# A change to a kernel

A Trainium2 kernel in Tile for eight cores. Each change is traced through the code before it is run; then its result is given, and at the end why.

## The inputs

From the reference program:

~~~python
kernel_name = 'mk_adaln_ffn_d1_seqx_r8_b13512'
~~~

The reference program's inputs, by name, type and shape, before any split over the cores:

~~~text
x: bfloat16 [32, 32, 256]
cond_2048: bfloat16 [32, 256]
L0_cond_coupling: bfloat16 [256, 256]
L0_cond_bias: bfloat16 [256]
L0_ffn_router_w: bfloat16 [256, 32]
L0_ffn_w_gate: bfloat16 [32, 256, 96]
L0_ffn_w_up: bfloat16 [32, 256, 96]
L0_ffn_w_down: bfloat16 [32, 96, 256]
L0_ffn_ws_gate: bfloat16 [256, 512]
L0_ffn_ws_up: bfloat16 [256, 512]
L0_ffn_ws_down: bfloat16 [512, 256]
~~~

## The kernel

This version passes the check below.

~~~python
import concourse.bass as bass
import concourse.tile as tile
from concourse import mybir
from concourse.dve_ops import TENSOR_ADD_SAT, TENSOR_SCALAR_MUL_SAT
F32 = mybir.dt.float32
BF16 = mybir.dt.bfloat16
ALU = mybir.AluOpType
ACT = mybir.ActivationFunctionType
T, NB, H, NJ = 32, 4, 256, 2
DT, EPS, ALPHA, BETA, CLAMP = 0.01, 0.08, 0.7, 0.8, 20.0
SHARD = ("core_a", "core_b", "hbm")
NE, NI, NS = 32, 96, 512
NK = NE * NI // 128
BOUNDS = (0, 8, 16, 24, 32)
def input_shard_spec():
    return {"x": (SHARD, None, None), "cond_2048": (SHARD, None)}
def linear_coefs():
    c = DT * EPS / 2.0
    b = BETA
    keys = ("pi", "Q", "R2", "R3", "R4")
    def comb(*terms):
        return {k: sum(f * v.get(k, 0.0) for f, v in terms) for k in keys}
    pi, Q, R2, R3, R4 = ({k: 1.0} for k in keys)
    p2 = comb((1 - c * b, pi), (c / 200, Q))
    p3 = comb((1, pi), (c / 200, R2), (-c * b, p2))
    p4 = comb((1, pi), (2 * c / 200, R3), (-2 * c * b, p3))
    w = comb((1 / 3, p2), (2 / 3, p3), ((1 - c * b) / 3, p4), (-1 / 3, pi), (c / 200, R4))
    sd2 = comb((-1, pi))
    sd3 = comb((1, Q), (-1, p2))
    sd4 = comb((1 / 3, Q), (-2 / 3, p3))
    sda = comb((1 / 3, R2), (2 / 3, R3), (-2 / 3, p3), (-1 / 3, p4))
    ps = w["R4"]
    w = {k: (v if k == "pi" else v / ps) for k, v in w.items()}
    for r in (sd2, sd3, sd4, sda):
        r["pi"] *= ps
    return dict(sd2=sd2, sd3=sd3, sd4=sd4, sda=sda, w=w), ps
class Feeder:
    def __init__(self):
        self.q = {"pe": [], "act": [], "dve": [], "pool": [], "sp": []}
        self.now = 0
    def add(self, eng, cost, fn, deps=(), front=False):
        item = dict(eng=eng, cost=cost, fn=fn, deps=list(deps), at=None)
        self.q[eng].insert(0 if front else len(self.q[eng]), item)
        return item
    LAG = {"pe": dict(act=8, dve=7, pe=0, pool=8), "act": dict(act=1, dve=4, pe=4, pool=4), "dve": dict(act=2, dve=1, pe=4, pool=2),
           "pool": dict(act=4, dve=4, pe=5, pool=1)}
    def ready(self, item, strict):
        for d in item["deps"]:
            if d["at"] is None or (strict and self.now - d["at"] < self.LAG[d["eng"]][item["eng"]]):
                return False
        return True
    def feed(self, eng, budget, tick=1):
        q = self.q[eng]
        i = 0
        while i < len(q):
            if q[i]["cost"] <= budget and self.ready(q[i], True):
                item = q.pop(i)
                item["fn"]()
                item["at"] = self.now
                budget -= item["cost"]
            elif eng == "pe":
                break
            else:
                i += 1
        self.now += tick
    def drain_one(self, eng):
        q = self.q[eng]
        if q and self.ready(q[0], False):
            item = q.pop(0)
            item["fn"]()
            item["at"] = self.now
            return True
        return False
    def drain(self, engines=("pe", "act", "dve", "pool", "sp")):
        moved = True
        while moved:
            moved = False
            for eng in engines:
                moved = self.drain_one(eng) or moved
        assert len(engines) < 5 or not any(self.q.values()), {k: len(v) for k, v in self.q.items()}
def kernel(tc, ins, outs):
    nc = tc.nc
    out = outs[0]
    x, cond = ins["x"], ins["cond_2048"]
    coup, bias = ins["L0_cond_coupling"], ins["L0_cond_bias"]
    eng = mybir.EngineType
    LC, PS = linear_coefs()
    PLO, PHI = (-CLAMP - ALPHA / BETA) / PS, (CLAMP - ALPHA / BETA) / PS
    with (
        tc.sbuf_pool(name="const", bufs=1) as cp,
        tc.sbuf_pool(name="work", bufs=3) as wp,
        tc.sbuf_pool(name="ffn", bufs=2) as fp,
        tc.tile_pool(name="dram", bufs=2, space=bass.MemoryType.DRAM) as dp,
    ):
        xt = cp.tile([128, H], BF16, name="xt")
        cb = cp.tile([NB, H], BF16, name="cb")
        bb = cp.tile([1, H], BF16, name="bb")
        cr = cp.tile([128, NJ, H], BF16, name="cr")
        nc.sync.dma_start(out=cb[:], in_=cond[:, :])
        nc.scalar.dma_start(out=cr[:], in_=coup[:, :].rearrange("(j m) k -> m j k", m=128))
        nc.sync.dma_start(out=xt[:], in_=x[:, :, :].rearrange("b t h -> t b h"))
        nc.sync.dma_start(out=bb[:], in_=bias[None, :])
        xtl = cp.tile([32, H], BF16, name="xtl")
        xtr = cp.tile([96, H], BF16, name="xtr")
        rwb = cp.tile([128, NJ, NE], BF16, name="rwb")
        wg = cp.tile([128, NJ, NE * NI], BF16, name="wg")
        wu = cp.tile([128, NJ, NE * NI], BF16, name="wu")
        wd = cp.tile([128, NK, H], BF16, name="wd")
        sg_w = cp.tile([128, NJ, NS], BF16, name="sg_w")
        su_w = cp.tile([128, NJ, NS], BF16, name="su_w")
        sd_w = cp.tile([128, 4, H], BF16, name="sd_w")
        nc.sync.dma_start(out=rwb[:], in_=ins["L0_ffn_router_w"][:, :].rearrange("(j p) e -> p j e", p=128))
        nc.sync.dma_start(out=sg_w[:], in_=ins["L0_ffn_ws_gate"][:, :].rearrange("(j p) s -> p j s", p=128))
        nc.sync.dma_start(out=su_w[:], in_=ins["L0_ffn_ws_up"][:, :].rearrange("(j p) s -> p j s", p=128))
        for e0 in (0, 16):
            for w, src in ((wg, "L0_ffn_w_gate"), (wu, "L0_ffn_w_up")):
                for j in range(NJ):
                    nc.sync.dma_start(out=w[:, j, e0 * NI:(e0 + 16) * NI].rearrange("p (e i) -> p e i", i=NI),
                                      in_=ins[src][e0:e0 + 16, j * 128:(j + 1) * 128, :].rearrange("e p i -> p e i"))
        for k0 in (0, NK // 2):
            nc.sync.dma_start(out=wd[:, k0:k0 + NK // 2, :],
                              in_=ins["L0_ffn_w_down"][:, :, :].rearrange("e i h -> (e i) h").rearrange("(k p) h -> p k h", p=128)[:, k0:k0 + NK // 2, :])
        nc.sync.dma_start(out=sd_w[:], in_=ins["L0_ffn_ws_down"][:, :].rearrange("(k p) h -> p k h", p=128))
        for u in range(2):
            nc.sync.dma_start(out=xtl[u * 16:u * 16 + 16, :], in_=x[:, BOUNDS[-2] + u:BOUNDS[-1]:2, :])
        for u in range(6):
            nc.sync.dma_start(out=xtr[u * 16:u * 16 + 16, :], in_=x[:, u:BOUNDS[-2]:6, :])
        CT = cp.tile([128, NJ, H], BF16, name="CT")
        CT23 = cp.tile([128, NJ, H], BF16, name="CT23")
        CT13 = cp.tile([128, NJ, H], BF16, name="CT13")
        ehat = cp.tile([128, T, 3, NJ, NB], F32, name="ehat")
        qtr = cp.tile([128, NJ, BOUNDS[-2] + 1, NB], F32, name="qtr")
        qft = cp.tile([128, NJ, 32], F32, name="qft")
        yT = cp.tile([128, NJ, 96], BF16, name="yT")
        ones = cp.tile([1, 128], BF16, name="ones")
        pb = cp.tile([128, 8], F32, name="pb")
        pb3 = cp.tile([128, 8], F32, name="pb3")
        pi0 = cp.tile([128, 8], F32, name="pi0")
        q0 = cp.tile([128, 8], F32, name="q0")
        warm = cp.tile([128, 1], F32, name="warm")
        ident = cp.tile([128, 128], BF16, name="ident")
        sel = cp.tile([NE, NE * NI], BF16, name="sel")
        cws = [(cp.tile([32, NE], BF16, name=f"cwz{i}"), cp.tile([32, 32], BF16, name=f"cwt{i}")) for i in range(2)]
        q2s = [cp.tile([128, 2, NJ, 128], BF16, name=f"q2{i}") for i in range(3)]
        zer = cp.tile([128, 32], BF16, name="zer")
        Qxs = [cp.tile([128, 8, 4], F32, name=f"Qx{i}") for i in range(2)]
        KF = [cp.tile([128, 8, 4], F32, name=f"KF{i}") for i in range(5)]
        KT = {}
        with tc.psum_pool(name="scan", bufs=1) as sp, tc.manual_schedule(engines={eng.PE, eng.Activation, eng.DVE, eng.Pool}):
            nc.gpsimd.memset(ident[:], 0.0)
            nc.gpsimd.affine_select(out=ident[:], in_=ident[:], compare_op=ALU.not_equal, fill=1.0,
                                    base=0, pattern=[[-1, 128]], channel_multiplier=1)
            nc.vector.memset(warm[:], 0.0)
            nc.scalar.activation(warm[:], warm[:], ACT.Silu)
            nc.vector.memset(zer[:], 0.0)
            nc.vector.memset(ones[:], 1.0)
            for kf, (U, r) in zip(KF, ((200.0, 1.0), (200.0, 1.0), (200.0, 1.0), (200.0 / 3.0, 1.0 / 3.0), (200.0, 2.0 / 3.0))):
                nc.vector.memset(kf[:], 0.0)
                nc.vector.memset(kf[:, :, 0], -r / (3.0 * U ** 3))
                nc.vector.memset(kf[:, :, 2], r / U)
            for qx in Qxs:
                nc.vector.memset(qx[:], 0.0)
            for key, cols in (("pi", ("sd3", "sd4", "sda", "w")), ("Q", ("sd4", "sda", "w"))):
                kt = KT[key] = cp.tile([128, len(cols), 8], F32, name=f"K{key}")
                for i, col in enumerate(cols):
                    nc.vector.memset(kt[:, i, :], LC[col][key])
            for z, _ in cws:
                nc.vector.memset(z[:], 0.0)
            nc.vector.memset(qft[:], 0.0)
            for q2 in q2s:
                nc.vector.memset(q2[:], 0.0)
            R = [[sp.tile([128, 512], F32, name=f"R{i}{b}") for b in range(2)] for i in range(2)]
            for i in range(2):
                for b in range(2):
                    nc.tensor.matmul(R[i][b][:, 0:32], lhsT=ident[:], rhs=zer[:], start=True, stop=True)
            pc = sp.tile([128, 16], BF16, name="lgT")
            for j in range(NJ):
                nc.tensor.transpose(pc[:, j * 4:j * 4 + 4], cb[:, j * 128:(j + 1) * 128], ident[0:4, 0:4])
            nc.vector.tensor_scalar_mul(q0[:], pc[:, 0:8], 200.0)
            T0 = wp.tile([128, 8], BF16, name="Tt")
            nc.scalar.activation(T0[:], q0[:], ACT.Tanh, scale=1.0 / 200.0)
            nc.vector.tensor_scalar(pi0[:], pc[:, 0:8], 1.0 / PS, -ALPHA / BETA / PS, op0=ALU.mult, op1=ALU.add)
            for o in (Qxs[0][:, :, 1:4], R[1][0][:, 0:8], R[1][1][:, 0:32].rearrange("p (e c) -> p e c", c=4)[:, :, 1:4]):
                src = q0[:].unsqueeze(2).broadcast_to((128, 8, 3)) if len(o.shape) == 3 else q0[:]
                nc.vector.tensor_scalar(o, src, 200.0 * CLAMP, -200.0 * CLAMP, op0=ALU.min, op1=ALU.max)
            nc.vector.tensor_scalar(pb[:], pi0[:], LC["sd2"]["pi"], -ALPHA / BETA, op0=ALU.mult, op1=ALU.add)
            nc.vector.tensor_scalar(pb3[:], pi0[:], LC["sd3"]["pi"], -ALPHA / BETA, op0=ALU.mult, op1=ALU.add)
            for jk in range(NJ):
                pT = sp.tile([128, H], BF16, name=f"GU{jk}")
                for jm in range(NJ):
                    nc.tensor.transpose(pT[:, jm * 128:(jm + 1) * 128], cr[:, jm, jk * 128:(jk + 1) * 128], ident[:])
                if jk == 0:
                    nc.vector.tensor_copy(CT[:, jk, :], pT[:])
                else:
                    nc.scalar.copy(CT[:, jk, :], pT[:])
            px = sp.tile([128, NJ, 128], F32, name="O")
            for j in range(NJ):
                nc.tensor.matmul(px[:, j, :], lhsT=xt[:, j * 128:(j + 1) * 128], rhs=ident[:], start=(j == 0), stop=False, skip_group_check=True)
            def add_bias(ta, tb):
                for j in range(NJ):
                    nc.tensor.matmul(px[:, j, ta:tb], lhsT=bb[:, j * 128:(j + 1) * 128], rhs=ones[:, ta:tb], start=False, stop=True, skip_group_check=True)
            add_bias(0, 3 * NB)
            nc.vector.tensor_tensor(KF[0][:, :, 3].rearrange("p (j b) -> p j b", b=NB), px[:, :, 0:NB], pb[:].rearrange("p (j b) -> p j b", b=NB), op=ALU.add)
            def ehat_first(ta, tb, c):
                f = 2.0 / 3.0 if c == 1 else 1.0
                nc.vector.tensor_scalar(ehat[:, ta:tb, c].rearrange("p t j b -> p j t b"),
                                        px[:, :, ta * NB:tb * NB].rearrange("p j (t b) -> p j t b", b=NB), f, -f * ALPHA / BETA, op0=ALU.mult, op1=ALU.add)
            for jk in range(NJ):
                nc.scalar.mul(CT23[:, jk, :], CT[:, jk, :], 2.0 / 3.0)
            fd = Feeder()
            def ehat_item(ta, tb, j):
                def f():
                    nc.vector.tensor_scalar_add(ehat[:, ta:tb, 0, j, :], px[:, j, ta * NB:tb * NB].rearrange("p (t b) -> p t b", b=NB), -ALPHA / BETA)
                return f
            i_x = fd.add("pe", 8, lambda: add_bias(3 * NB, 128))
            i_e = [fd.add("dve", 130, ehat_item(ta, tb, j), [i_x]) for ta, tb in ((3, 10), (10, 18), (18, 25), (25, T)) for j in range(NJ)]
            def ehat_part(ta, tb, c):
                def f():
                    nc.scalar.activation(ehat[:, ta:tb, c], ehat[:, ta:tb, 0], ACT.Copy, scale=2.0 / 3.0 if c == 1 else 1.0)
                return f
            def sel_items(c0, c1):
                fd.add("pool", 1, lambda: nc.gpsimd.memset(sel[:, c0:c1], 1.0))
                for mul, b0 in ((1, 0), (-1, NI - 1)):
                    fd.add("pool", 1, lambda mul=mul, b0=b0: nc.gpsimd.affine_select(
                        out=sel[:, c0:c1], in_=sel[:, c0:c1], compare_op=ALU.is_ge, fill=0.0, base=mul * c0 + b0,
                        pattern=[[mul, c1 - c0]], channel_multiplier=-NI * mul))
            for c0 in range(0, NE * NI, 384):
                sel_items(c0, c0 + 384)
            fd.add("act", 120, lambda: nc.scalar.mul(rwb[:], rwb[:], 0.5))
            for ta, tb in ((3, 7), (7, 12), (12, 17), (17, 22), (22, 27), (27, T)):
                for c in (1, 2):
                    fd.add("act", 240, ehat_part(ta, tb, c), i_e if tb > 25 else i_e[0:2] if tb <= 10 else i_e[0:6])
            def route(NT, rows, lgp, cwz, cwt, tl, late=False):
                st = {}
                def mk(name, shape, dt=F32):
                    st[name] = tl(shape, dt, name)
                    return st[name]
                def r_max():
                    nc.vector.max(mk("m8", [32, 8])[rows, :], lgp()[rows, 0:NE])
                def r_mk():
                    nc.vector.tensor_scalar(mk("mk", [32, NE])[rows, :], lgp()[rows, 0:NE], st["m8"][rows, 3:4], None, op0=ALU.is_ge)
                def r_th():
                    nc.scalar.activation(mk("th", [32, NE])[rows, :], lgp()[rows, 0:NE], ACT.Tanh, bias=st["m8"][rows, 0:1], scale=-1.0)
                def r_dn():
                    nc.vector.tensor_scalar_add(mk("dn", [32, NE])[rows, :], st["th"][rows, :], 1.0)
                def r_dna():
                    nc.scalar.activation(mk("dn", [32, NE])[rows, :], st["th"][rows, :], ACT.Copy, bias=1.0)
                def r_e1():
                    nc.vector.scalar_tensor_tensor(mk("e1", [32, NE])[rows, :], in0=st["th"][rows, :], scalar=-1.0, op0=ALU.add, in1=st["mk"][rows, :], op1=ALU.mult)
                def r_rc(c0=0, c1=NE):
                    rc = mk("rc", [32, NE]) if c0 == 0 else st["rc"]
                    nc.vector.reciprocal(rc[rows, c0:c1], st["dn"][rows, c0:c1])
                def r_rcp(c0):
                    def r_rcq():
                        r_rc(c0, c0 + 8)
                    return r_rcq
                def r_ex():
                    nc.vector.scalar_tensor_tensor(mk("ex", [32, NE])[rows, :], in0=st["th"][rows, :], scalar=-1.0, op0=ALU.add, in1=st["rc"][rows, :], op1=ALU.mult)
                def r_ems():
                    nc.vector.scalar_tensor_tensor(mk("em", [32, NE])[rows, :], in0=lgp()[rows, 0:NE], scalar=st["m8"][rows, 3:4], op0=ALU.is_ge,
                                                   in1=st["ex"][rows, :], op1=ALU.mult, accum_out=mk("ss", [32, 1])[rows, :])
                def r_emu():
                    nc.vector.scalar_tensor_tensor(mk("em", [32, NE])[rows, :], in0=st["e1"][rows, :], scalar=1.0, op0=ALU.mult,
                                                   in1=st["rc"][rows, :], op1=ALU.mult, accum_out=mk("ss", [32, 1])[rows, :])
                def r_cwd():
                    nc.vector.tensor_scalar(cwz[rows, :], st["em"][rows, :], st["rs"][rows, :], None, op0=ALU.mult)
                def r_rs():
                    nc.vector.reciprocal(mk("rs", [32, 1])[rows, :], st["ss"][rows, :])
                def r_cw():
                    nc.scalar.activation(cwz[rows, :], st["em"][rows, :], ACT.Copy, scale=st["rs"][rows, :])
                def r_tr():
                    nc.vector.transpose(cwt[:], cwz[:])
                if late:
                    return [r_max, r_mk, r_th, r_dn, r_e1, r_rc, r_emu, r_rs, r_cwd, r_tr]
                return [("dve", r_max), ("act", r_th), ("act", r_dna), *[("dve", r_rcp(c0)) for c0 in range(0, NE, 8)],
                        ("dve", r_ex), ("dve", r_ems),
                        ("dve", r_rs), ("act", r_cw), ("dve", r_tr)]
            def mm_logits(dst, q2, part):
                for j in range(NJ):
                    nc.tensor.matmul(dst, lhsT=q2[:, part, j, :], rhs=rwb[:, j, :], start=(part == 0 and j == 0), stop=(part == 1 and j == NJ - 1))
            def mm_bcast(dst, cwt, i, NT):
                k = TILES[i][1]
                nc.tensor.matmul(dst, lhsT=sel[:, k * 128:(k + 1) * 128], rhs=cwt[:, 0:NT], start=True, stop=True)
            def mm_gu(G, U, kind, i, cols, qbc):
                for dst, we, ws in ((G, wg, sg_w), (U, wu, su_w)):
                    for j in range(NJ):
                        w = (we if kind == "e" else ws)[:, j, i * 128:(i + 1) * 128]
                        nc.tensor.matmul(dst[:, cols], lhsT=w, rhs=qbc[j], start=(j == 0), stop=(j == NJ - 1))
            TILES = [("s", k) for k in range(4)] + [("e", 3 * g + m) for m in range(3) for g in range(8)]
            def chunk(c):
                t0, t1 = BOUNDS[c], BOUNDS[c + 1]
                NT = (t1 - t0) * NB
                tok = slice(t0 * NB, t1 * NB)
                rows = slice(0, NT)
                q2 = q2s[c % 2]
                qbc = [q2[:, 0, j, 0:NT] for j in range(NJ)]
                qsrc = qtr[:, :, t0 + 1:t1 + 1, :].rearrange("p j t b -> p j (t b)")
                cwz, cwt = cws[c % 2]
                st = {}
                def conv_hi():
                    nc.scalar.activation(q2[:, 0, :, 0:NT], qsrc, ACT.Copy, scale=1.0 / 200.0)
                def conv_lo():
                    nc.vector.scalar_tensor_tensor(q2[:, 1, :, 0:NT], in0=qsrc, scalar=1.0 / 200.0, op0=ALU.mult, in1=q2[:, 0, :, 0:NT], op1=ALU.subtract)
                i_conv = [fd.add("act", 200, conv_hi)]
                i_lo = fd.add("dve", 130, conv_lo, i_conv)
                def logits():
                    st["lg"] = sp.tile([128, 512], F32, name="lgT")
                    for part in range(2):
                        mm_logits(st["lg"][:, 0:NE], q2, part)
                def bcast(m, h):
                    def f():
                        if m % 2 == 0 and h == 0:
                            cbp.append(sp.tile([128, 512], F32, name=("lgT", "GU0")[m // 2]))
                        c0 = m % 2 * 256
                        for k in range(h * 4, h * 4 + 4):
                            mm_bcast(cbp[m // 2][:, c0 + k * NT:c0 + (k + 1) * NT], cwt, 4 + 8 * m + k, NT)
                    return f
                def bevac(m):
                    def f():
                        nc.scalar.copy(cbc[:, m * 8 * NT:(m + 1) * 8 * NT], cbp[m // 2][:, m % 2 * 256:m % 2 * 256 + 8 * NT])
                    return f
                NG = 4
                n = len(TILES) // NG
                groups = [TILES[i * n:(i + 1) * n] for i in range(NG)]
                gs = [{} for _ in range(NG)]
                cbp = []
                cbc = fp.tile([128, NK * NT], BF16, name="cbc")
                hu, hw = (fp.tile([128, len(TILES) * NT], BF16, name=nm) for nm in ("huc", "hwc"))
                def gu(gi, slot):
                    def f():
                        if slot == 0:
                            gs[gi]["GU"] = sp.tile([128, 512], F32, name=f"GU{gi % 2}")
                        mm_gu(gs[gi]["GU"], gs[gi]["GU"][:, 256:512], *groups[gi][slot], slice(slot * NT, (slot + 1) * NT), qbc)
                    return f
                def silu(gi):
                    def f():
                        gs[gi]["sg"] = fp.tile([128, 256], BF16, name="sg", bufs=8)
                        nc.scalar.activation(gs[gi]["sg"][:, 0:n * NT], gs[gi]["GU"][:, 0:n * NT], ACT.Silu)
                    return f
                def cpu(gi):
                    def f():
                        gs[gi]["ub"] = fp.tile([128, 256], BF16, name="ub", bufs=8)
                        nc.scalar.copy(gs[gi]["ub"][:, 0:n * NT], gs[gi]["GU"][:, 256:256 + n * NT])
                    return f
                def mulh(gi):
                    def f():
                        nc.gpsimd.tensor_tensor(hu[:, gi * n * NT:(gi + 1) * n * NT], gs[gi]["sg"][:, 0:n * NT], gs[gi]["ub"][:, 0:n * NT], op=ALU.mult)
                    return f
                def mulc(i0, i1, e):
                    def f():
                        e.tensor_tensor(hw[:, i0 * NT:i1 * NT], hu[:, i0 * NT:i1 * NT], cbc[:, (i0 - 4) * NT:(i1 - 4) * NT], op=ALU.mult)
                    return f
                def down(i0, i1):
                    def f():
                        for i in range(i0, i1):
                            if i == 0:
                                st["O"] = sp.tile([128, NJ, NT], F32, name="O")
                            kind, k = TILES[i]
                            w, h = (wd, hw) if kind == "e" else (sd_w, hu)
                            for j in range(NJ):
                                nc.tensor.matmul(st["O"][:, j, :], lhsT=w[:, k, j * 128:(j + 1) * 128], rhs=h[:, i * NT:(i + 1) * NT],
                                                 start=(i == 0 and j == 0), stop=(i == len(TILES) - 1), skip_group_check=True)
                    return f
                ig0 = [fd.add("pe", 4, gu(0, s_), i_conv) for s_ in range(3)]
                p = fd.add("pe", 4, logits, [i_lo])
                ig0 += [fd.add("pe", 4, gu(0, s_), i_conv) for s_ in range(3, n)]
                for e_, r in route(NT, rows, lambda: st["lg"], cwz, cwt, lambda sh, dt, nm: fp.tile(sh, dt, name=nm)):
                    p = fd.add(e_, dict(dve=dict(r_rs=80, r_ems=165, r_max=105, r_tr=105, r_ex=105, r_rcq=120)[r.__name__] if e_ == "dve" else 0, act=150, pool=1)[e_], r, [p])
                i_cw = p
                su = []
                for gi in range(NG):
                    ig = ig0 if gi == 0 else [fd.add("pe", 4, gu(gi, s_), i_conv + (su[gi - 2] if gi >= 2 else [])) for s_ in range(n)]
                    su.append([fd.add("act", 50 + 27 * NT * n // 32, silu(gi), ig), fd.add("act", 50 + 27 * NT * n // 32, cpu(gi), ig)])
                i_h = [fd.add("pool", 2, mulh(gi), su[gi]) for gi in range(NG)]
                for i0 in (0, 2):
                    fd.add("pe", 4, down(i0, i0 + 2), i_h[0:1])
                i_b = [fd.add("act", 270, bevac(m), [fd.add("pe", 4, bcast(m, h), [i_cw] + su[2]) for h in range(2)]) for m in range(3)]
                for i0 in range(4, len(TILES), 4):
                    e_ = "dve" if i0 % 8 == 4 else "pool"
                    i_w = fd.add(e_, 140 if e_ == "dve" else 2, mulc(i0, i0 + 4, nc.vector if e_ == "dve" else nc.gpsimd),
                                 [i_b[(i0 - 4) // 8], i_h[i0 // n], i_h[(i0 + 3) // n]])
                    for i1 in (i0, i0 + 2):
                        p = fd.add("pe", 4, down(i1, i1 + 2), [i_w])
                def evac(ta, tb):
                    def f():
                        nc.scalar.copy(yT[:].rearrange("p j (u b v) -> p j u b v", b=NB, v=4)[:, :, ta % 6:ta % 6 + tb - ta, :, ta // 6],
                                       st["O"][:, :, (ta - t0) * NB:(tb - t0) * NB].rearrange("p j (u b) -> p j u b", b=NB))
                    return f
                cut = (t0 // 6 + 1) * 6
                for ta, tb in ((t0, cut), (cut, t1)):
                    fd.add("act", 150, evac(ta, tb), [p])
            def A(i):
                return R[i][0][:, 0:8]
            def Dx(i):
                return R[i][1][:, 0:32].rearrange("p (e c) -> p e c", c=4)
            def qslot(t):
                if t <= BOUNDS[-2]:
                    return qtr[:, :, t, :]
                u = t - 1 - BOUNDS[-2]
                c = u % 2 * 16 + u // 2
                return qft[:, :, c:c + 13:4]
            def v3(ap):
                return ap.rearrange("p (j b) -> p j b", b=NB)
            def x3(ap):
                return ap.unsqueeze(2).broadcast_to((128, ap.shape[1], 3))
            def mmT(i, b, Tt, W, lo=0, hi=4):
                for jm, jk in ((0, 0), (1, 0), (0, 1), (1, 1))[lo:hi]:
                    rhs = Tt[:, jk * 4:jk * 4 + 4]
                    o = A(i)[:, jm * 4:jm * 4 + 4] if b == 0 else Dx(i)[:, jm * 4:jm * 4 + 4, 1:4]
                    nc.tensor.matmul(o, lhsT=W[:, jk, jm * 128:(jm + 1) * 128], rhs=rhs if b == 0 else x3(rhs),
                                     start=False, stop=True, skip_group_check=True)
            def mmF(i, b, Fx):
                F = Fx[:, :, 3]
                nc.tensor.matmul(A(i) if b == 0 else Dx(i)[:, :, 1:4], lhsT=ident[:], rhs=F if b == 0 else x3(F),
                                 start=False, stop=True, skip_group_check=True)
            def passes(i, Tt, Fx, W, first, m):
                mmT(i, first, Tt, W)
                mmT(i, 1 - first, Tt, W, 0, m)
                mmF(i, first, Fx)
                mmT(i, 1 - first, Tt, W, m, 4)
                mmF(i, 1 - first, Fx)
            def stt(o, in0, sc, in1):
                nc.vector.scalar_tensor_tensor(o, in0=in0, scalar=sc, op0=ALU.mult, in1=in1, op1=ALU.add)
            def clip(o, src):
                nc.vector.tensor_scalar(o, src, 200.0 * CLAMP, -200.0 * CLAMP, op0=ALU.min, op1=ALU.max)
            def seeds(i, src, sc, add):
                for b in (0, 1):
                    if b == 0:
                        stt(A(i), src[:, :, 1], sc, add)
                    else:
                        stt(Dx(i)[:, :, 1:4], src[:, :, 1:4], sc, x3(add))
            def tanh(src, U):
                Tt = wp.tile([128, 8], BF16, name="Tt")
                nc.scalar.activation(Tt[:], src, ACT.Tanh, scale=1.0 / U)
                return Tt
            def cubic(src, kf):
                Fx = wp.tile([128, 8, 4], BF16, name="Fx")
                nc.vector.tensor_tensor_scan(Fx[:].rearrange("p e c -> p (e c)"), src.rearrange("p e c -> p (e c)"),
                                             kf[:].rearrange("p e c -> p (e c)"), 0.0, ALU.mult, ALU.add)
                return Fx
            def w8(name):
                return wp.tile([128, 8], F32, name=name)
            def l0(t, pi):
                m = wp.tile([128, 4, 8], F32, name="L0")
                nc.gpsimd.tensor_tensor(m[:], KT["pi"][:], pi.unsqueeze(1).broadcast_to((128, 4, 8)), op=ALU.mult)
                nc.gpsimd.tensor_tensor(m[:, 0:3, :], m[:, 0:3, :], ehat[:, t].rearrange("p c j b -> p c (j b)"), op=ALU.add)
                return m
            def e1(t):
                return ehat[:, t, 0].rearrange("p j b -> p (j b)")
            L0 = wp.tile([128, 3, 8], F32, name="L0")
            mQ = wp.tile([128, 3, 8], F32, name="mQ")
            L1 = wp.tile([128, 3, 8], F32, name="L1")
            S3 = wp.tile([128, 8], F32, name="S3")
            nc.gpsimd.tensor_tensor(L0[:], KT["pi"][:, 1:4, :], pi0[:].unsqueeze(1).broadcast_to((128, 3, 8)), op=ALU.mult)
            nc.gpsimd.tensor_tensor(mQ[:], KT["Q"][:], Qxs[0][:, :, 1].unsqueeze(1).broadcast_to((128, 3, 8)), op=ALU.mult)
            nc.gpsimd.tensor_tensor(L1[:], mQ[:], L0[:], op=ALU.add)
            nc.vector.tensor_tensor(v3(S3[:]), px[:, :, 0:NB], v3(pb3[:]), op=ALU.add)
            F1 = cubic(Qxs[0][:], KF[0])
            for c in range(1, 3):
                ehat_first(0, 1, c)
            for t in range(T):
                T1 = T0 if t == 0 else tanh(A(0), 200.0)
                Qx = Qxs[t % 2]
                Q = Qx[:, :, 1]
                if t > 0:
                    q = Dx(0)[:, :, 1:4]
                    clip(Qx[:, :, 1:4], q)
                    clip(A(1), q[:, :, 0])
                    clip(Dx(1)[:, :, 1:4], q)
                    F1 = cubic(Qx[:], KF[t % 2])
                if t > 0:
                    nc.scalar.copy(qslot(t), v3(Q))
                fd.feed("act", 400 if t else 0)
                if t == T - 1:
                    q2t = q2s[2]
                    i_hi = fd.add("act", 100, lambda: nc.scalar.activation(q2t[:, 0, :, 0:32], qft[:], ACT.Copy, scale=1.0 / 200.0), front=True)
                    fd.add("dve", 140, lambda: nc.vector.scalar_tensor_tensor(
                        q2t[:, 1, :, 0:32], in0=qft[:], scalar=1.0 / 200.0, op0=ALU.mult, in1=q2t[:, 0, :, 0:32], op1=ALU.subtract), [i_hi], front=True)
                if t in BOUNDS[1:-1]:
                    chunk(BOUNDS.index(t) - 1)
                if t > 0:
                    mQ = wp.tile([128, 3, 8], F32, name="mQ")
                    nc.vector.tensor_tensor(mQ[:], KT["Q"][:], Q.unsqueeze(1).broadcast_to((128, 3, 8)), op=ALU.mult)
                seeds(0, Qx, LC["sd3"]["Q"], S3[:] if t == 0 else L0[:, 0, :])
                if t > 0:
                    L1 = wp.tile([128, 3, 8], F32, name="L1")
                    nc.vector.tensor_tensor(L1[:], mQ[:], L0[:, 1:4, :], op=ALU.add)
                else:
                    nc.vector.tensor_tensor(L1[:, 0:2, :], L1[:, 0:2, :], ehat[:, 0, 1:3].rearrange("p c j b -> p c (j b)"), op=ALU.add)
                fd.feed("dve", 80 if t else 0)
                fd.feed("pool", 2)
                passes(1, T1, F1, CT, 0, 2)
                fd.feed("pe", 12 if t else 0)
                T2 = tanh(A(1), 200.0)
                if t == 0:
                    nc.scalar.mul(CT13[:, 0, :], CT[:, 0, :], 1.0 / 3.0)
                fd.feed("act", 500 if t else 0)
                F2 = cubic(Dx(1), KF[2])
                L2 = [w8(f"L2{i}") for i in range(2)]
                stt(L2[0][:], Dx(1)[:, :, 1], LC["sda"]["R2"], L1[:, 1, :])
                stt(L2[1][:], Dx(1)[:, :, 1], LC["w"]["R2"], L1[:, 2, :])
                stt(A(1), A(1), LC["sd4"]["R2"], L1[:, 0, :])
                stt(Dx(1)[:, :, 1:4], Dx(1)[:, :, 1:4], LC["sd4"]["R2"], x3(L1[:, 0, :]))
                fd.feed("dve", 120, 2)
                if t == 0:
                    for c in range(3):
                        ehat_first(1, 3, c)
                passes(0, T2, F2, CT, 0, 1)
                fd.feed("pe", 11 if t else 0)
                fd.feed("pool", 2, 0)
                T3 = tanh(A(0), 200.0)
                if t == 0:
                    nc.scalar.mul(CT13[:, 1, :], CT[:, 1, :], 1.0 / 3.0)
                fd.feed("act", 500 if t else 0)
                F3 = cubic(Dx(0), KF[4])
                R3 = Dx(0)
                w3 = w8("w3")
                stt(w3[:], Dx(0)[:, :, 1], LC["w"]["R3"], L2[1][:])
                stt(A(0), A(0), LC["sda"]["R3"], L2[0][:])
                stt(Dx(0)[:, :, 1:4], R3[:, :, 1:4], LC["sda"]["R3"], x3(L2[0][:]))
                fd.feed("dve", 165, 2)
                passes(1, T3, F3, CT23, 0, 1)
                fd.feed("pe", 4 if t % 8 >= 6 else 0)
                mmT(0, 0, T3, CT23)
                mmT(0, 1, T3, CT23)
                mmF(0, 1, F3)
                fd.feed("pool", 1, 0)
                T4 = tanh(A(1), 200.0 / 3.0)
                fd.feed("act", 500)
                F4 = cubic(Dx(1), KF[3])
                if t < T - 1:
                    pn = w8("pn")
                    nc.vector.custom_op(TENSOR_ADD_SAT, out=pn[:], in0=Dx(1)[:, :, 1], in1=w3[:], s0=PHI, s1=PLO)
                    fd.feed("dve", 165)
                    stt(KF[(t + 1) % 2][:, :, 3], pn[:], LC["sd2"]["pi"], e1(t + 1))
                    L0 = l0(t + 1, pn[:])
                mmT(0, 1, T4, CT13)
                mmF(0, 0, F3)
                mmF(0, 1, F4)
                mmT(0, 0, T4, CT13)
                mmF(0, 0, F4)
                fd.feed("pe", 13)
            t0 = BOUNDS[-2]
            NT = (T - t0) * NB
            rows = slice(0, NT)
            q2 = q2s[2]
            last = slice(NT - 13, NT, 4)
            D0 = v3(Dx(0)[:, :, 1])
            nc.vector.custom_op(TENSOR_SCALAR_MUL_SAT, out=q2[:, 0, :, last], in0=D0, s0=1.0 / 200.0, s1=1.0, imm2=CLAMP)
            nc.vector.custom_op(TENSOR_SCALAR_MUL_SAT, out=qft[:, :, last], in0=D0, s0=1.0 / 200.0, s1=1.0, imm2=CLAMP)
            nc.vector.tensor_tensor(q2[:, 1, :, last], qft[:, :, last], q2[:, 0, :, last], op=ALU.subtract)
            print("left", {k: len(v) for k, v in fd.q.items()})
            fd.drain(("act", "dve", "pool"))
            print("left", {k: len(v) for k, v in fd.q.items()})
            qbc = [q2[:, 0, j, 0:NT] for j in range(NJ)]
            GR = (0, 12, 22, 28)
            hu, hw = (cp.tile([128, len(TILES) * NT], BF16, name=nm) for nm in ("hu", "hw"))
            def bank(name):
                return sp.tile([128, 512], F32, name=name)
            def tail_gu(G, U, i0, i1):
                for i in range(i0, i1):
                    mm_gu(G, U, *TILES[i], slice((i - i0) * NT, (i - i0 + 1) * NT), qbc)
            def tail_sg(G, i0, i1):
                sg = fp.tile([128, 512], BF16, name="sgl")
                nc.scalar.activation(sg[:, 0:(i1 - i0) * NT], G[:, 0:(i1 - i0) * NT], ACT.Silu)
                return sg
            def tail_u(U, i0, i1):
                ub = fp.tile([128, 512], BF16, name="ubl")
                nc.scalar.copy(ub[:, 0:(i1 - i0) * NT], U[:, 0:(i1 - i0) * NT])
                return ub
            def tail_h(sg, U, i0, i1):
                nc.vector.tensor_tensor(hu[:, i0 * NT:i1 * NT], sg[:, 0:(i1 - i0) * NT], U[:, 0:(i1 - i0) * NT], op=ALU.mult)
            def tail_bc(B, i0, i1):
                for i in range(i0, i1):
                    mm_bcast(B[:, (i - i0) * NT:(i - i0 + 1) * NT], cwt, i, NT)
            def tail_w(B, i0, i1, b0):
                nc.vector.tensor_tensor(hw[:, i0 * NT:i1 * NT], hu[:, i0 * NT:i1 * NT], B[:, (i0 - b0) * NT:(i1 - b0) * NT], op=ALU.mult)
            def tail_down(dst, i0, i1):
                for i in range(i0, i1):
                    w, h = (wd, hw) if TILES[i][0] == "e" else (sd_w, hu)
                    for j in range(NJ):
                        nc.tensor.matmul(dst[:, j * NT:(j + 1) * NT], lhsT=w[:, TILES[i][1], j * 128:(j + 1) * 128], rhs=h[:, i * NT:(i + 1) * NT],
                                         start=(i == 0 and j == 0), stop=True, skip_group_check=True)
            lg = bank("lgT")
            for part in range(2):
                mm_logits(lg[:, 0:NE], q2, part)
            cwz, cwt = cws[1]
            for r in route(NT, rows, lambda: lg, cwz, cwt, lambda sh, dt, nm: fp.tile(sh, dt, name=nm), late=True):
                r()
            (G0, U0), (G1, U1) = R
            tail_gu(G0, U0, *GR[0:2])
            sg0 = tail_sg(G0, *GR[0:2])
            ub0 = tail_u(U0, *GR[0:2])
            tail_h(sg0, ub0, *GR[0:2])
            tail_gu(G1, U1, *GR[1:3])
            sg1 = tail_sg(G1, *GR[1:3])
            ub1 = tail_u(U1, *GR[1:3])
            G2, U2 = bank("GU0"), bank("GU1")
            tail_gu(G2, U2, *GR[2:4])
            sg2 = tail_sg(G2, *GR[2:4])
            B0, B1, B2 = bank("lgT"), G0, U0
            tail_bc(B0, 4, 12)
            tail_bc(B1, 12, 20)
            tail_bc(B2, 20, 28)
            fd.drain()
            tail_w(B0, 4, 12, 4)
            tail_h(sg1, ub1, *GR[1:3])
            tail_w(B1, 12, 20, 12)
            tail_h(sg2, U2, *GR[2:4])
            tail_w(B2, 20, 22, 20)
            tail_w(B2, 22, 28, 20)
            O, Z = G1, G2
            tail_down(O, 0, 4)
            NTE = BOUNDS[-2] * NB
            res1 = cp.tile([128, H], BF16, name="res1")
            po = U1[:].bitcast(BF16)
            for j in range(NJ):
                nc.tensor.transpose(po[0:NTE, j * 128:(j + 1) * 128], yT[:, j, :], ident[:])
            nc.vector.tensor_tensor(res1[0:NTE, :], po[0:NTE, 0:H], xtr[:], op=ALU.add)
            tail_down(O, 4, 22)
            yr = cp.tile([128, NJ * NT], BF16, name="yr")
            nc.scalar.copy(yr[:], O[:, 0:NJ * NT])
            nc.tensor.matmul(Z[0:NT, 0:H], lhsT=ident[0:NT, 0:NT], rhs=xtl[:], start=True, stop=False, skip_group_check=True)
            for i in range(22, 28):
                nc.tensor.matmul(Z[0:NT, 0:H], lhsT=hw[:, i * NT:(i + 1) * NT], rhs=wd[:, TILES[i][1], :], start=False, stop=True, skip_group_check=True)
            for j in range(NJ):
                nc.tensor.matmul(Z[0:NT, j * 128:(j + 1) * 128], lhsT=yr[:, j * NT:(j + 1) * NT], rhs=ident[:], start=False, stop=True, skip_group_check=True)
            res2 = cp.tile([32, H], BF16, name="res2")
            nc.vector.tensor_copy(res2[:, 0:128], Z[0:NT, 0:128])
            nc.scalar.copy(res2[:, 128:H], Z[0:NT, 128:H])
        every1 = cp.tile([128, 6 * H], BF16, name="every1")
        every2 = cp.tile([128, 2 * H], BF16, name="every2")
        for every, src, u, dst in ((every1, res1[0:NTE, :], 6, out[:, 0:t0, :]), (every2, res2[:], 2, out[:, t0:T, :])):
            with tc.collective(replica_groups=[list(range(8))], shared_outs=[every[:]], sems=1) as cc:
                (recv,) = cc.sems
                inc = cc.remote_dma_broadcast_einops(every[:], src, remote_sem=recv, repeat="R (u p) f -> S (R p) (u f)", sizes=dict(u=u))
                cc.wait_inc(recv, inc, acquire=[every[:]])
            nc.sync.dma_start(out=dst.rearrange("r (v u) h -> r v (u h)", u=u), in_=every[:])
~~~

## The check

Each version is built for the chip and then run in the instruction-level simulator with its race detector on. The run must end, and the outputs must be finite and agree with the reference within bounds. A version can fail by a data race, a semaphore race, a deadlock, NaN or inf, wrong values, a read of memory that it has not written, or a refusal by the build. The simulator fills memory that was never written with NaN and refuses most reads of bytes that still belong to an earlier tile. Tile gives a tile its slot at its first write; tiles of one tag take their slots in the order in which the code first writes them, while other ready work may be reordered; a deadlock over slots is found when the kernel is built.

## Change 1, to the kernel above

~~~diff
--- before.py
+++ after.py
@@ -139,8 +139,9 @@
         q0 = cp.tile([128, 8], F32, name="q0")
         warm = cp.tile([128, 1], F32, name="warm")
         ident = cp.tile([128, 128], BF16, name="ident")
-        sel = cp.tile([NE, NE * NI], BF16, name="sel")
-        cws = [(cp.tile([32, NE], BF16, name=f"cwz{i}"), cp.tile([32, 32], BF16, name=f"cwt{i}")) for i in range(2)]
+        sel = cp.tile([128, NE * NI], BF16, name="sel")
+        one = cp.tile([128, 192], BF16, name="one")
+        cws = [(cp.tile([32, NE], BF16, name=f"cwz{i}"), cp.tile([128, 32], BF16, name=f"cwt{i}")) for i in range(2)]
         q2s = [cp.tile([128, 2, NJ, 128], BF16, name=f"q2{i}") for i in range(3)]
         zer = cp.tile([128, 32], BF16, name="zer")
         Qxs = [cp.tile([128, 8, 4], F32, name=f"Qx{i}") for i in range(2)]
@@ -164,8 +165,9 @@
                 kt = KT[key] = cp.tile([128, len(cols), 8], F32, name=f"K{key}")
                 for i, col in enumerate(cols):
                     nc.vector.memset(kt[:, i, :], LC[col][key])
-            for z, _ in cws:
+            for z, zt in cws:
                 nc.vector.memset(z[:], 0.0)
+                nc.vector.memset(zt[:], 0.0)
             nc.vector.memset(qft[:], 0.0)
             for q2 in q2s:
                 nc.vector.memset(q2[:], 0.0)
@@ -218,14 +220,13 @@
                 def f():
                     nc.scalar.activation(ehat[:, ta:tb, c], ehat[:, ta:tb, 0], ACT.Copy, scale=2.0 / 3.0 if c == 1 else 1.0)
                 return f
-            def sel_items(c0, c1):
-                fd.add("pool", 1, lambda: nc.gpsimd.memset(sel[:, c0:c1], 1.0))
-                for mul, b0 in ((1, 0), (-1, NI - 1)):
-                    fd.add("pool", 1, lambda mul=mul, b0=b0: nc.gpsimd.affine_select(
-                        out=sel[:, c0:c1], in_=sel[:, c0:c1], compare_op=ALU.is_ge, fill=0.0, base=mul * c0 + b0,
-                        pattern=[[mul, c1 - c0]], channel_multiplier=-NI * mul))
-            for c0 in range(0, NE * NI, 384):
-                sel_items(c0, c0 + 384)
+            def sel_item(c0, c1, mul, b0, src):
+                fd.add("pool", 1, lambda: nc.gpsimd.affine_select(out=sel[:, c0:c1], in_=src, compare_op=ALU.is_ge, fill=0.0, base=mul * c0 + b0,
+                                                                  pattern=[[mul, c1 - c0]], channel_multiplier=-NI * mul))
+            fd.add("pool", 1, lambda: nc.gpsimd.memset(one[:], 1.0))
+            for c0 in range(0, NE * NI, 192):
+                sel_item(c0, c0 + 192, 1, 0, one[:])
+                sel_item(c0, c0 + 192, -1, NI - 1, sel[:, c0:c0 + 192])
             fd.add("act", 120, lambda: nc.scalar.mul(rwb[:], rwb[:], 0.5))
             for ta, tb in ((3, 7), (7, 12), (12, 17), (17, 22), (22, 27), (27, T)):
                 for c in (1, 2):
@@ -269,7 +270,7 @@
                 def r_cw():
                     nc.scalar.activation(cwz[rows, :], st["em"][rows, :], ACT.Copy, scale=st["rs"][rows, :])
                 def r_tr():
-                    nc.vector.transpose(cwt[:], cwz[:])
+                    nc.vector.transpose(cwt[0:32, :], cwz[:])
                 if late:
                     return [r_max, r_mk, r_th, r_dn, r_e1, r_rc, r_emu, r_rs, r_cwd, r_tr]
                 return [("dve", r_max), ("act", r_th), ("act", r_dna), *[("dve", r_rcp(c0)) for c0 in range(0, NE, 8)],
@@ -606,18 +607,18 @@
             tail_w(B0, 4, 12, 4)
             tail_h(sg1, ub1, *GR[1:3])
             tail_w(B1, 12, 20, 12)
+            NTE = BOUNDS[-2] * NB
+            res1 = cp.tile([128, H], BF16, name="res1")
+            po = U1[:].bitcast(BF16)
             tail_h(sg2, U2, *GR[2:4])
             tail_w(B2, 20, 22, 20)
             tail_w(B2, 22, 28, 20)
+            nc.vector.tensor_tensor(res1[0:NTE, :], po[0:NTE, 0:H], xtr[:], op=ALU.add)
             O, Z = G1, G2
-            tail_down(O, 0, 4)
-            NTE = BOUNDS[-2] * NB
-            res1 = cp.tile([128, H], BF16, name="res1")
-            po = U1[:].bitcast(BF16)
+            tail_down(O, 0, 12)
             for j in range(NJ):
                 nc.tensor.transpose(po[0:NTE, j * 128:(j + 1) * 128], yT[:, j, :], ident[:])
-            nc.vector.tensor_tensor(res1[0:NTE, :], po[0:NTE, 0:H], xtr[:], op=ALU.add)
-            tail_down(O, 4, 22)
+            tail_down(O, 12, 22)
             yr = cp.tile([128, NJ * NT], BF16, name="yr")
             nc.scalar.copy(yr[:], O[:, 0:NJ * NT])
             nc.tensor.matmul(Z[0:NT, 0:H], lhsT=ident[0:NT, 0:NT], rhs=xtl[:], start=True, stop=False, skip_group_check=True)
~~~

### Trace

1. The hunks in order.
   - Hunk 1: `sel` grows from [32, 3072] to [128, 3072] BF16; new `one` [128, 192] BF16; each `cwt` grows from [32, 32] to [128, 32].
   - Hunk 2: `nc.vector.memset(zt[:], 0.0)` for both `cwt` tiles.
   - Hunk 3: `sel` is built in 16 blocks of 192 columns, each by two `affine_select`s, the first reading `one`, the second in place.
   - Hunk 4: `r_tr` writes `cwt[0:32, :]`.
   - Hunk 5: in the tail, `res1`, `po` and the DVE add that reads `po` move up; `tail_down(O, 0, 12)` replaces `0, 4`, then the transposes into `po`, then `tail_down(O, 12, 22)`.

2. Space for hunk 1. A tile with fewer partitions still reserves its bytes on all 128, so `sel` stays at 6144 bytes per partition and `cwt` at 64. The growth is `one`, 384 bytes. Growth is small; the sum is skipped.

3. Is `sel` right on the 128 rows? Row p, column c is kept where c - 96p >= 0 and -c + 95 + 96p >= 0. For the first block, c0=0: base 0, pattern [[1,192]], multiplier -96; rows 0 and 1 keep columns 0..95 and 96..191. For c0=192: base 192; then base -192+95, pattern -1, multiplier 96; rows 2 and 3 hold the ones. For the last, c0=2880: 2880-96p >= 0 gives p <= 30 at the first column; rows 30 and 31 hold the ones. Rows 32..127 begin at column 3072, outside, so all are 0. `fill=0.0` on the first pass writes zero where the test fails, and the in-place second pass keeps the rest. Values agree with the old construction on rows 0..31.

4. Queue of the Feeder. `fd.add("pool", 1, lambda: nc.gpsimd.memset(one[:], 1.0))` is first on the pool queue. The items have no deps, and `feed` for pool takes every item that fits, from i=0, so order is kept. `sel_item` takes its c0, c1, mul, b0 and src as function arguments, so the lambda binds them per call; no late binding. Count: 33 items against 24 before. Pool feeds per trip are budget 2, 2, 1, thus 5 items; 33 items finish in about 7 trips. `chunk` is first called at t=8, and its broadcast is later still. At t=0 `fd.feed("pool", 2)` also runs. So `sel` is emitted before any `mm_bcast`. If it were late, the read would come before the write; 7 < 8 closes that.

5. The matmul operands in `mm_bcast`: `lhsT=sel[:, k*128:(k+1)*128]` is [128,128]; `rhs=cwt[:, 0:NT]` is [128, 32]. Contraction is 128 on both. Rows 32..127 of `cwt` are written by the memset of hunk 2, `for z, zt in cws`, before the loop, and no later line writes them; `r_tr` writes `cwt[0:32, :]`, 32x32, from `cwz` 32x32, both BF16. Products there are 0 times 0. The broadcast is finite and unchanged. `mm_bcast` in the tail uses `cws[1]`, also zeroed. Hunk 4 closes.

6. Pool to Pool across SBUF: the second `affine_select` reads the partitions each core wrote itself, and Tile orders the dependency in any case.

7. Hunk 5. Text order after the change on DVE: `tail_h(sg2...)`, two `tail_w`, then `nc.vector.tensor_tensor(res1[0:NTE, :], po[0:NTE, 0:H], xtr[:], op=ALU.add)`. Only afterwards do the lines `nc.tensor.transpose(po[0:NTE, j * 128:(j + 1) * 128], yT[:, j, :], ident[:])` appear. Is there some other earlier writer of `po`? In the new text `po = U1[:].bitcast(BF16)` is a plain alias and the transposes stand once, below `tail_down(O, 0, 12)`.

8. What does the add read, then? Tile takes dependencies from the tracing order, so the add is a reader of whatever U1 holds at that point, and the transposes become a later writer that must wait for it. U1 is `R[1][1]`. Its last writers before the add: `tail_gu(G1, U1, *GR[1:3])`, covering 10 tiles of NT=32, columns 0..319, F32, on all 128 partitions. `po[0:96, 0:256]` in BF16 is the first 512 bytes, that is F32 columns 0..127 of U1: tiles 12 to 15 of the up projection. These bytes are written, so the read is not of unwritten memory, and U1 is not released: `R` is a single tile held throughout, and the bitcast is of the same tile.

9. The value: each F32 up-projection word is read as two BF16s. The high half is the truncated projection value; the low half is 16 mantissa bits read as a BF16. The latter are nearly random: sign, an 8-bit exponent and 7 mantissa bits. `res1` should be `yT` transposed plus `xtr`; it becomes these halves plus `xtr`.

10. Would NaN or inf be met first? A low half with exponent field all ones occurs with probability near 1/256 for well-spread mantissas. `res1` has 96 x 256 = 24576 elements, half of them low halves, 12288; about 48 of them would be NaN or inf patterns. Are the low mantissa bits well spread? U1 is an F32 accumulation of 256 BF16 by BF16 products over two passes; the sums carry full mantissas, since each product has up to 16 significant bits and terms differ in exponent. So the low 16 bits are well spread. The output of `tensor_tensor` is BF16; NaN plus finite stays NaN, and huge patterns such as exponent 254 stay finite. NaN is thus expected in `res1`, which goes out through `every1` to `out[:, 0:t0, :]`.

11. Is that read a race? U1 matmuls on PE precede the add, and `tail_u(U1...)` on ACT also reads U1 by an earlier line; the semaphores are generated by Tile from tracked accesses, and the scheduler serializes same-bank pairs of engines. The bitcast view still names the same tile. The following transposes wait as a write after read. No race, and no cycle: the add does not need the transposes.

12. The rest of hunk 5: `tail_down(O, 0, 12)` reads `hw` tiles 4..11, written by `tail_w(B0, 4, 12, 4)`, and `hu` tiles 0..3. O is G1, read by `tail_sg` earlier; the `start=True` at i=0 is still the first. `tail_down(O, 12, 22)` reads `hw` 12..21, from two `tail_w`s. The sums are unchanged. The transposes then write a `po` which nobody reads.

13. Weighing. The first fault is the DVE add traced before the transposes that were to feed it; it is certain on every schedule. `res1` carries reinterpreted F32 words, with dozens of NaN or inf patterns expected among 12288 low halves, seen at the add or in the output. Wrong finite values would be the finding only if the low halves never had an all-ones exponent, which is improbable at this count. The forecast is failure by NaN or inf, wrong values second.

Verdict before the run: it produces NaN or inf (chance of passing: 2 in 100).

### Result

The version produced NaN or inf.

~~~text
concourse.bass_interp.WorkerFailure: Worker process crashed during simulation: 1 (exit code 1), 2 (exit code 1), 3 (exit code 1), 4 (exit code 1), 5 (exit code 1), 6 (exit code 1), 7 (exit code 1), 8 (exit code 1)
Worker 1 raised bass_rust.NonfiniteError: R11_225 has 41 nan elements, 0.16682942708333331%
(The other workers' errors are in this exception's `raised`, and on stderr.)
~~~

## Trying a fix

Steps 7 to 10 found it: the add reads `po` before the transposes. The 41 nan elements are 0.1668% of 24576, the 96 x 256 elements of `po[0:NTE, 0:H]` or `res1[0:NTE, :]`; which one `R11_225` names is not printed. The add must follow both transposes.

~~~diff
--- before.py
+++ after.py
@@ -614,9 +614,9 @@
             tail_w(B2, 20, 22, 20)
             tail_w(B2, 22, 28, 20)
-            nc.vector.tensor_tensor(res1[0:NTE, :], po[0:NTE, 0:H], xtr[:], op=ALU.add)
             O, Z = G1, G2
             tail_down(O, 0, 12)
             for j in range(NJ):
                 nc.tensor.transpose(po[0:NTE, j * 128:(j + 1) * 128], yT[:, j, :], ident[:])
+            nc.vector.tensor_tensor(res1[0:NTE, :], po[0:NTE, 0:H], xtr[:], op=ALU.add)
             tail_down(O, 12, 22)
             yr = cp.tile([128, NJ * NT], BF16, name="yr")
~~~

Traced after both transposes, the add depends on them and reads transposed `yT`. PE needs only `tail_w` results and `yT` before them, so no cycle arises. The later `tail_down(O, 12, 22)` does not touch `U1`. What the NaN may have hidden is the widened `sel` and `cwt`: 33 Pool items at 5 per trip finish before `chunk` first runs, and rows 32 to 127 are zero in both. A pass is likely. Chance of passing: 94 in 100.

The patched version passed the check.

The run confirms that the add, traced below both transposes, cures the fault (not run on a chip). It adds no order beyond that dependency and keeps `tail_down(O, 0, 12)` ahead of the transposes; no hunk was tested alone. Two corrections: `name=f"R{i}{b}"` does print that `R11_225` is `R[1][1]`, thus `U1`. PE also needs `hu` from `tail_h`, and the transposes wait for `tail_u(U1, ...)`.

## Why change 1 failed

Dependencies follow the order in which the code traces the accesses to a tile, as step 8 has it: a read depends on the writers above it, and a writer below it only waits for the read. Before the change the `for j in range(NJ)` transposes stood above the add, and that order alone protected it.

A chip would be harmed too: by the printed code `res1` never receives `yT`, and it is sent to `out[:, 0:t0, :]` (not run).

The trace in hindsight. One phrase of step 8 is wrong: `R` is not a single tile but two lists of two tiles, each with its own name. The argument stands, since `U1` is one of them and the bitcast is of that tile. Steps 7 and 8 decided the case and, apart from that phrase, hold. Step 10 expected about 48 NaN or inf patterns; the run reported 41 NaN, which settles the doubt over whether the low bits are spread, and over NaN against finite wrong values. The message names the operand of the add, so the check stopped there; step 13 had left "seen at the add or in the output" open. The `sel` and `cwt` findings of steps 3 to 5 are borne out by the pass of the patched version, which keeps those lines.

To carry over. When a reader of a reused tile is moved, check that the writer meant to feed it still stands above it in the code; with an older value in the tile, the read is legal and only its contents are wrong.
